# A change to a kernel

A Trainium2 kernel in Tile for eight cores. Each change is traced through the code before it is run; then its result is given, and at the end why.

## The inputs

From the reference program:

~~~python
kernel_name = 'mk_metaformer_d1_conv_nhwc512_r4_652646'
~~~

The reference program's inputs, by name, type and shape, before any split over the cores:

~~~text
x: bfloat16 [1, 32, 128, 128]
L0_conv_z2: bfloat16 [1, 32, 128, 128]
L0_conv_z3: bfloat16 [1, 32, 128, 128]
L0_conv_ln1_w: bfloat16 [32]
L0_conv_ln1_b: bfloat16 [32]
L0_conv_ln2_w: bfloat16 [32]
L0_conv_ln2_b: bfloat16 [32]
L0_conv_ln3_w: bfloat16 [32]
L0_conv_ln3_b: bfloat16 [32]
L0_conv_ln5_w: bfloat16 [32]
L0_conv_ln5_b: bfloat16 [32]
L0_conv_l1_w: bfloat16 [32, 32]
L0_conv_l1_b: bfloat16 [32]
L0_conv_l2_w: bfloat16 [32, 32]
L0_conv_l2_b: bfloat16 [32]
L0_conv_l3_w: bfloat16 [32, 32]
L0_conv_l3_b: bfloat16 [32]
L0_conv_l4_w: bfloat16 [32, 32]
L0_conv_l4_b: bfloat16 [32]
L0_conv_l5_w: bfloat16 [32, 32]
L0_conv_l5_b: bfloat16 [32]
L0_conv_g1_w: bfloat16 [32, 32]
L0_conv_g1_b: bfloat16 [32]
L0_conv_g2_w: bfloat16 [32, 32]
L0_conv_g2_b: bfloat16 [32]
L0_conv_g3_w: bfloat16 [32, 32]
L0_conv_g3_b: bfloat16 [32]
L0_conv_g4_w: bfloat16 [32, 32]
L0_conv_g4_b: bfloat16 [32]
L0_conv_g5_w: bfloat16 [32, 32]
L0_conv_g5_b: bfloat16 [32]
L0_ffn_W_g: bfloat16 [128, 8]
L0_ffn_w1: bfloat16 [8, 128, 512]
L0_ffn_b1: bfloat16 [8, 512]
L0_ffn_w2: bfloat16 [8, 512, 128]
L0_ffn_b2: bfloat16 [8, 128]
~~~

## The kernel

This version passes the check below. Lines that stand in the diff are not repeated here, as marked.

~~~python
# ... lines 1 to 6 stand in the diff
F32 = mybir.dt.float32
# ... lines 8 to 147 stand in the diff
            mv = wk.tile([128, 4, 2], F32, name="mv")
            for g in range(4):
# ... lines 150 to 155 stand in the diff
            S.activation(rx[:], lx[:], A.Exp, scale=-0.5)
# ... lines 157 to 244 stand in the diff
            d5 = wk.tile([128, 4, 128], BF, name="d5")
# ... lines 246 to 252 stand in the diff
            S.activation(l5[:], pv[:, 0:128], A.Ln, bias=e5)
            r5 = wk.tile([128, 128], BF, name="r5")
# ... lines 255 to 273 stand in the diff
                V.bn_stats(st[:, g, :], x1[:, g, :])
            for g in range(4):
                V.bn_aggr(mv[:, g, :], st[:, g, :])
            lx = wk.tile([128, 4], F32, name="lx2")
# ... lines 278 to 296 stand in the diff
                lg = wk.tile([128, 4, 8], F32, name="lg")
                V.tensor_copy(lg[:], pl[:, 0, 0:32].rearrange("p (g e) -> p g e", g=4))
                mx = wk.tile([128, 4, 8], F32, name="mx")
                for g in range(4):
                    V.max(mx[:, g, :], lg[:, g, :])
                sh = wk.tile([128, 4, 8], F32, name="sh")
                V.tensor_sub(sh[:], lg[:], mx[:, :, 0:1].broadcast_to([128, 4, 8]))
                th = wk.tile([128, 4, 8], F32, name="th")
                S.activation(th[:], sh[:], A.Tanh, scale=0.5)
                den = wk.tile([128, 4, 8], F32, name="den")
                V.tensor_scalar(den[:], th[:], -1.0, 1.0, OP.mult, OP.add)
                V.reciprocal(den[:], den[:])
                ex = wk.tile([128, 4, 8], F32, name="ex")
                V.scalar_tensor_tensor(ex[:], th[:], 1.0, den[:], OP.add, OP.mult)
                sm = wk.tile([128, 4], F32, name="sm")
                V.reduce_sum(sm[:], ex[:], axis=AX.X)
                V.reciprocal(sm[:], sm[:])
                V.tensor_tensor(sh[:], lg[:], mx[:, :, 1:2].broadcast_to([128, 4, 8]), OP.is_ge)
                V.tensor_mul(ex[:], ex[:], sh[:])
# ... lines 316 to 327 stand in the diff
            def up(e, h):
                pu = ps.tile([128, 2, 512], F32, name="pu", tag="up", bufs=3)
                for k in range(2):
                    T.matmul(pu[:, k, :], w1[:, e, 2 * h + k, :], t1[:], start=True, stop=True)
                hh = wk.tile([128, 2, 512], BF, name="hh", tag="hh", bufs=6)
# ... lines 333 to 339 stand in the diff
                                 start=(f == 0 and g == 0), stop=(f == 3 and g == 3))
# ... lines 341 to 357 stand in the diff
~~~

## The check

Each version is built for the chip and then run in the instruction-level simulator with its race detector on. The run must end, and the outputs must be finite and agree with the reference within bounds. A version can fail by a data race, a semaphore race, a deadlock, NaN or inf, wrong values, a read of memory that it has not written, or a refusal by the build. The simulator fills memory that was never written with NaN and refuses most reads of bytes that still belong to an earlier tile. Tile gives a tile its slot at its first write; tiles of one tag take their slots in the order in which the code first writes them, while other ready work may be reordered; a deadlock over slots is found when the kernel is built.

## Change 1, to the kernel above

~~~diff
--- before.py
+++ after.py
@@ -1,6 +1,4 @@
 from concourse import mybir
-import concourse.bass as bass
-from concourse.kernels.custom_comms import mesh
 A = mybir.ActivationFunctionType
 OP = mybir.AluOpType
 BF = mybir.dt.bfloat16
@@ -8,140 +6,151 @@
 AX = mybir.AxisListType
 G8 = [list(range(8))]
 ROWS = ("core_a", "core_b", "hbm")
-PROJ = ["l1", "l2", "g1", "g2", "l3", "g3", "l4", "g4", "g5"]
+PROJ = ["l3", "g3", "l4", "g4", "l1", "g1", "l2", "g2", "g5"]
+NORM = [("ln2", 0, 2), ("ln3", 2, 4), ("ln1", 4, 9)]
 def input_shard_spec():
     s = (None, None, ROWS, None)
     return {"x": s, "L0_conv_z2": s, "L0_conv_z3": s}
-def rows_dst(tile):
-    return tile
 def kernel(tc, ins, outs):
     nc = tc.nc
     V, S, T, P = nc.vector, nc.scalar, nc.tensor, nc.gpsimd
     ins = {k: v[:] for k, v in ins.items()}
     C = {k[len("L0_conv_"):]: v for k, v in ins.items() if k.startswith("L0_conv_")}
     out = outs[0][:]
-    with tc.sbuf_pool(name="sb", bufs=1) as sb:
-        raw = {}
-        for k, src in (("z2", C["z2"]), ("z3", C["z3"]), ("x", ins["x"])):
-            t = sb.tile([128, 4, 128], BF, name="raw_" + k)
-            for a in range(4):
-                eng = nc.sync if a % 2 == 0 else nc.scalar
-                eng.dma_start(
-                    out=t[32 * a:32 * a + 32],
-                    in_=src[:, :, 4 * a:4 * a + 4, :].rearrange("o c g j -> (o c) g j"),
-                )
-            raw[k] = t
-        wrep = sb.tile([128, 9, 32], BF, name="wrep")
-        brow = sb.tile([1, 9, 32], BF, name="brow")
-        for m, n in enumerate(PROJ):
-            e = (nc.sync, nc.scalar)[m % 2]
-            e.dma_start(out=wrep[:, m, :], in_=C[n + "_w"].unsqueeze(0).broadcast_to([4, 32, 32]))
-            e.dma_start(out=brow[:, m, :], in_=C[n + "_b"].unsqueeze(0))
-        lnv = sb.tile([128, 8], BF, name="lnv")
-        cols = {}
-        for q, n in enumerate(["ln1_w", "ln1_b", "ln2_w", "ln2_b", "ln3_w", "ln3_b", "g5_b", "l5_b"]):
-            nc.gpsimd.dma_start(out=lnv[:, q:q + 1], in_=C[n].unsqueeze(0).unsqueeze(2).broadcast_to([4, 32, 1]))
-            cols[n] = lnv[:, q:q + 1]
-        w5r = sb.tile([128, 4, 32], BF, name="w5r")
-        nc.gpsimd.dma_start(
-            out=w5r[:], in_=C["l5_w"].rearrange("(r a) d -> r a d", a=4).unsqueeze(1).broadcast_to([8, 16, 4, 32]))
-        ln5w = sb.tile([128, 4], BF, name="ln5w")
-        nc.gpsimd.dma_start(
-            out=ln5w[:], in_=C["ln5_w"].rearrange("(r a) -> r a", a=4).unsqueeze(1).broadcast_to([8, 16, 4]))
-        w5 = sb.tile([32, 32], BF, name="w5")
-        nc.gpsimd.dma_start(out=w5[:], in_=C["l5_w"])
-        ln5b = sb.tile([32, 1], BF, name="ln5b")
-        nc.gpsimd.dma_start(out=ln5b[:], in_=C["ln5_b"].unsqueeze(1))
-        wg = sb.tile([128, 8], BF, name="wg")
-        nc.gpsimd.dma_start(out=wg[:], in_=ins["L0_ffn_W_g"])
-        b1 = sb.tile([1, 8, 512], BF, name="b1")
-        nc.gpsimd.dma_start(out=b1[:], in_=ins["L0_ffn_b1"].unsqueeze(0))
-        b2 = sb.tile([8, 128], BF, name="b2")
-        nc.gpsimd.dma_start(out=b2[:], in_=ins["L0_ffn_b2"])
-        w1r = sb.tile([128, 8, 512], BF, name="w1r")
-        w2 = sb.tile([128, 8, 4, 128], BF, name="w2")
-        for h in range(2):
-            nc.sync.dma_start(out=w1r[:, 4 * h:4 * h + 4], in_=ins["L0_ffn_w1"][4 * h:4 * h + 4].rearrange("e h f -> h e f"))
-        for h in range(2):
-            nc.sync.dma_start(
-                out=w2[:, 4 * h:4 * h + 4],
-                in_=ins["L0_ffn_w2"][4 * h:4 * h + 4].rearrange("e (p c) h -> p e c h", c=4))
-        ones = sb.tile([128, 128], BF, name="ones")
-        P.memset(ones[:], 1.0)
-        ident = sb.tile([128, 128], BF, name="ident")
+    def f2(ap):
+        return ap.rearrange("p a b -> p (a b)")
+    with tc.sbuf_pool(name="sb", bufs=1) as sb, tc.manual_schedule():
+        def tl(name, shape, dt=BF):
+            return sb.tile(shape, dt, name=name)
+        raw = {k: tl("raw_" + k, [128, 4, 128]) for k in ("x", "z2", "z3")}
+        wr_ = tl("wraw", [32, 9, 32])
+        brow = tl("brow", [1, 9, 32])
+        lnw = tl("lnw", [32, 3])
+        lnb = tl("lnb", [32, 3])
+        gb = tl("gb", [128, 2])
+        w5r = tl("w5r", [128, 4, 32])
+        ln5w = tl("ln5w", [128, 4])
+        w5 = tl("w5", [32, 32])
+        ln5b = tl("ln5b", [32, 1])
+        wg = tl("wg", [128, 8])
+        b1 = tl("b1", [1, 8, 512])
+        b2 = tl("b2", [8, 128])
+        w1r = tl("w1r", [128, 8, 512])
+        w2 = tl("w2", [128, 8, 4, 128])
+        p23 = tl("p23", [128, 8, 16, 2, 4])
+        z1 = tl("z1", [128, 8, 16, 2, 4])
+        p23r = tl("p23r", [128, 8, 16, 2, 4])
+        z1r = tl("z1r", [128, 8, 16, 2, 4])
+        zs = tl("zs", [128, 4, 128])
+        zr = tl("zr", [128, 4, 128])
+        ob = tl("ob", [128, 4, 128])
+        full = tl("full", [128, 8, 4, 128])
+        S.preload_act_table_set("natural_log_exp_and_others")
+        for k, src in (("x", ins["x"]), ("z2", C["z2"]), ("z3", C["z3"])):
+            nc.sync.dma_start(out=f2(raw[k][:]), in_=src.rearrange("o c (a g) j -> a (o c) (g j)", a=4))
+        ones = tl("ones", [128, 128])
+        V.memset(ones[:], 1.0)
+        for m, n in enumerate(PROJ[:8]):
+            nc.sync.dma_start(out=wr_[:, m, :], in_=C[n + "_w"])
+        for m, n in enumerate(PROJ[:8]):
+            nc.sync.dma_start(out=brow[:, m, :], in_=C[n + "_b"].unsqueeze(0))
+        nc.sync.dma_start(out=w1r[:], in_=ins["L0_ffn_w1"].rearrange("e h f -> h e f"))
+        nc.sync.dma_start(out=wr_[:, 8, :], in_=C["g5_w"])
+        nc.sync.dma_start(out=w5[:], in_=C["l5_w"])
+        nc.sync.dma_start(out=ln5b[:], in_=C["ln5_b"].unsqueeze(1))
+        nc.sync.dma_start(out=b1[:], in_=ins["L0_ffn_b1"].unsqueeze(0))
+        nc.sync.dma_start(out=w2[:], in_=ins["L0_ffn_w2"].rearrange("e (p c) h -> p e c h", c=4))
+        nc.sync.dma_start(out=wg[:], in_=ins["L0_ffn_W_g"])
+        nc.sync.dma_start(out=b2[:], in_=ins["L0_ffn_b2"])
+        ident = tl("ident", [128, 128])
         P.affine_select(out=ident[:], in_=ones[:], pattern=[[-1, 128]], compare_op=OP.is_equal,
                         fill=0.0, base=0, channel_multiplier=1)
-        bd1 = sb.tile([128, 4, 32], BF, name="bd1")
+        for q, n in enumerate(["ln2", "ln3", "ln1"]):
+            P.dma_start(out=lnw[:, q:q + 1], in_=C[n + "_w"].unsqueeze(1))
+        bd1 = tl("bd1", [128, 4, 32])
         P.affine_select(out=bd1[:], in_=ones[:].rearrange("p (a c) -> p a c", a=4), pattern=[[-32, 4], [0, 32]],
                         compare_op=OP.is_ge, fill=0.0, base=0, channel_multiplier=1)
         P.affine_select(out=bd1[:], in_=bd1[:], pattern=[[32, 4], [0, 32]],
                         compare_op=OP.is_ge, fill=0.0, base=31, channel_multiplier=-1)
-        cen = sb.tile([128, 128], BF, name="cen")
-        V.scalar_tensor_tensor(cen[:], bd1[:].rearrange("p a c -> p (a c)"), -1.0 / 32, ident[:], OP.mult, OP.add)
-        bo32 = sb.tile([128, 128], BF, name="bo32")
-        V.tensor_scalar(bo32[:], bd1[:].rearrange("p a c -> p (a c)"), 1.0 / 32, None, OP.mult)
-        mi = sb.tile([128, 16], F32, name="mi")
-        V.reduce_sum(mi[:], ident[:].rearrange("p (r i) -> p i r", i=16), axis=AX.X)
-        mi32 = sb.tile([128, 8, 16], BF, name="mi32")
-        V.tensor_scalar(mi32[:], mi[:].unsqueeze(1).broadcast_to([128, 8, 16]), 1.0 / 32, None, OP.mult)
-        eps = sb.tile([128, 2], F32, name="eps")
+        for q, n in enumerate(["ln2", "ln3", "ln1"]):
+            P.dma_start(out=lnb[:, q:q + 1], in_=C[n + "_b"].unsqueeze(1))
+        P.dma_start(out=w5r[:], in_=C["l5_w"].rearrange("(r a) d -> r a d", a=4).unsqueeze(1).broadcast_to([8, 16, 4, 32]))
+        P.dma_start(out=ln5w[:], in_=C["ln5_w"].rearrange("(r a) -> r a", a=4).unsqueeze(1).broadcast_to([8, 16, 4]))
+        P.dma_start(out=brow[:, 8, :], in_=C["g5_b"].unsqueeze(0))
+        P.dma_start(out=gb[:, 1:2], in_=C["l5_b"].unsqueeze(0).unsqueeze(2).broadcast_to([4, 32, 1]))
+        eps = tl("eps", [128, 2], F32)
         V.memset(eps[:, 0:1], 1e-5)
         V.memset(eps[:, 1:2], 1e-6)
         e5, e6 = eps[:, 0:1], eps[:, 1:2]
-        wl = sb.tile([128, 9, 32], BF, name="wl")
-        bd = sb.tile([128, 9, 8, 4, 4], BF, name="bd")
-        bg5 = sb.tile([128, 4, 32], BF, name="bg5")
-        cj = sb.tile([1, 9, 32], BF, name="cj")
-        cp = sb.tile([128, 2], F32, name="cp")
-        k5 = sb.tile([128, 4, 16, 32], BF, name="k5")
-        w1 = sb.tile([128, 8, 4, 128], BF, name="w1")
-        wgc = sb.tile([128, 8], BF, name="wgc")
-        p23 = sb.tile([128, 8, 16, 2, 4], BF, name="p23")
-        z1 = sb.tile([128, 8, 16, 2, 4], BF, name="z1")
-        p23r = sb.tile([128, 8, 16, 2, 4], BF, name="p23r")
-        z1r = sb.tile([128, 8, 16, 2, 4], BF, name="z1r")
-        g5 = sb.tile([128, 512], F32, name="g5")
-        zs = sb.tile([128, 4, 128], BF, name="zs")
-        zr = sb.tile([128, 4, 128], BF, name="zr")
-        with tc.psum_pool(name="ps1", bufs=1) as ps, tc.sbuf_pool(name="wk", bufs=1) as wk:
+        bd = tl("bd", [128, 9, 4, 32])
+        P.memset(bd[:], 0.0)
+        t1 = tl("t1", [128, 512])
+        P.memset(t1[:], 1.0)
+        drop = tl("drop", [128, 128])
+        P.memset(drop[:], -1.0)
+        P.affine_select(out=drop[:], in_=drop[:], pattern=[[0, 128]], compare_op=OP.is_ge,
+                        fill=0.0, base=-127, channel_multiplier=1)
+        last = tl("last", [1, 128])
+        P.memset(last[:], 0.0)
+        P.memset(last[:, 127:128], 1.0)
+        cen = tl("cen", [128, 128])
+        V.scalar_tensor_tensor(cen[:], f2(bd1[:]), -1.0 / 32, ident[:], OP.mult, OP.add)
+        cenr = tl("cenr", [32, 4, 32])
+        V.tensor_scalar(cenr[:], ident[0:32, 0:32].unsqueeze(1).broadcast_to([32, 4, 32]), -1.0 / 32, None, OP.add)
+        b4 = tl("b4", [128, 4, 8])
+        V.tensor_scalar(b4[:], bd1[:, :, 0:8], 1.0 / 32, None, OP.mult)
+        b4r = tl("b4r", [128, 4, 32])
+        V.tensor_scalar(b4r[:].rearrange("p g (a b) -> p g a b", a=4),
+                        bd1[:, :, 0:8].unsqueeze(1).broadcast_to([128, 4, 4, 8]), 1.0 / 8, None, OP.mult)
+        selt = tl("selt", [128, 128])
+        mi = tl("mi", [128, 16], F32)
+        mi32 = tl("mi32", [128, 8, 16])
+        cj = tl("cj", [1, 9, 32])
+        cp = tl("cp", [128, 2], F32)
+        k5 = tl("k5", [128, 4, 16, 32])
+        w1 = tl("w1", [128, 8, 4, 128])
+        wgc = tl("wgc", [128, 8])
+        g5 = tl("g5", [128, 512], F32)
+        cc_ = tc.collective(replica_groups=G8, sems=4,
+                            shared_outs=[p23r[:].rearrange("p r i t c -> p r (i t c)"),
+                                         z1r[:].rearrange("p r i t c -> p r (i t c)"),
+                                         f2(zr[:]), full[:].rearrange("p r g j -> p r (g j)")])
+        with cc_ as cc, tc.psum_pool(name="ps1", bufs=1) as ps, tc.sbuf_pool(name="wk", bufs=1) as wk:
             def bank(name):
                 return ps.tile([128, 512], F32, name=name, tag="t", bufs=4)
-            lnof = [(0, 4, "ln1"), (4, 6, "ln2"), (6, 8, "ln3"), (8, 9, "ln1")]
-            for a, b, n in lnof:
-                V.tensor_scalar(wl[:, a:b, :], wrep[:, a:b, :], cols[n + "_w"], None, OP.mult)
-            pw = bank("pw")
-            T.matmul(pw[:, 0:288], cen[:], wl[:].rearrange("p m c -> p (m c)"), start=True, stop=True)
-            pwv = pw[:, 0:288].rearrange("p (m s c) -> p m s c", m=9, c=4)
-            for a in range(4):
-                V.tensor_scalar(bd[:, :, :, a, :], pwv, bd1[:, a, 0:1], None, OP.mult)
-            V.tensor_mul(bg5[:], pw[:, 256:288].unsqueeze(1).broadcast_to([128, 4, 32]), bd1[:])
-            pc = bank("pc")
-            pcv = pc[:, 0:288].rearrange("p (m c) -> p m c", m=9)
-            T.matmul(pc[0:1, 0:288], ones[0:1, 0:1], brow[:].rearrange("p m c -> p (m c)"), start=True, stop=False)
-            for a, b, n in lnof:
-                T.matmul(pcv[0:1, a:b, :], cols[n + "_b"][0:32], wrep[0:32, a:b, :], start=False, stop=(a == 8))
-            S.copy(cj[:], pcv[0:1])
-            pk = bank("pk")
-            wc = wk.tile([32, 2, 4, 32], BF, name="wc")
-            V.tensor_copy(wc[:, 0], wrep[0:32, 8, :].unsqueeze(1).broadcast_to([32, 4, 32]))
-            V.tensor_copy(wc[:, 1], w5[:].unsqueeze(1).broadcast_to([32, 4, 32]))
-            T.matmul(pk[:, 0:1], wc[:, 0].rearrange("p i c -> p (i c)"), cols["ln1_b"][0:32], start=True, stop=False)
-            T.matmul(pk[:, 1:2], wc[:, 1].rearrange("p i c -> p (i c)"), ln5b[:], start=False, stop=True)
-            V.tensor_add(cp[:], pk[:, 0:2], lnv[:, 6:8])
-            V.tensor_scalar(cp[:, 0:1], cp[:, 0:1], 0.5, None, OP.mult)
-            def norm_c(src, n):
+            def warm(n, k):
+                for q in range(k):
+                    T.matmul(n[:, 0:512], ones[:], junk[:], start=True, stop=True)
+            junk = wk.tile([128, 512], BF, name="junk")
+            V.memset(junk[:], 0.0)
+            pj = bank("pj")
+            warm(pj, 4)
+            pst = bank("pst")
+            T.matmul(pst[:, 0:128], f2(b4r[:]), ident[:], start=True, stop=True)
+            V.tensor_copy(selt[:], pst[:, 0:128])
+            def centre(src, n):
                 d = bank("d_" + n)
-                T.matmul(d[:], cen[:], src[:].rearrange("p g j -> p (g j)"), start=True, stop=True)
+                T.matmul(d[:], cen[:], f2(src[:]), start=True, stop=True)
                 sq = wk.tile([128, 4, 128], BF, name="sq_" + n)
-                S.activation(sq[:].rearrange("p g j -> p (g j)"), d[:], A.Square)
+                S.activation(f2(sq[:]), d[:], A.Square)
+                return sq
+            def var(sq, n):
                 v = bank("v_" + n)
-                T.matmul(v[:], bo32[:], sq[:].rearrange("p g j -> p (g j)"), start=True, stop=True)
-                ln = wk.tile([128, 512], F32, name="ln_" + n)
-                S.activation(ln[:], v[:], A.Ln, bias=e5)
-                rs = wk.tile([128, 512], BF, name="rs_" + n)
+                for g in range(4):
+                    T.matmul(v[32 * g:32 * g + 32, 0:128], f2(b4[:]), sq[:, g, :], start=True, stop=True,
+                             tile_position=(0, 32 * g))
+                ln = wk.tile([128, 128], F32, name="ln_" + n)
+                S.activation(ln[:], v[:, 0:128], A.Ln, bias=e5)
+                rs = wk.tile([128, 128], BF, name="rs_" + n)
                 S.activation(rs[:], ln[:], A.Exp, scale=-0.5)
+                return rs
+            def scale(src, rs, n):
+                r = bank("r_" + n)
+                for g in range(4):
+                    T.matmul(r[:, 128 * g:128 * g + 128], selt[32 * g:32 * g + 32, :], rs[32 * g:32 * g + 32, :],
+                             start=(g == 0), stop=(g == 3), tile_position=(32 * g, 0))
                 a = wk.tile([128, 4, 128], BF, name="a_" + n)
-                V.tensor_mul(a[:].rearrange("p g j -> p (g j)"), src[:].rearrange("p g j -> p (g j)"), rs[:])
+                V.tensor_mul(f2(a[:]), f2(src[:]), r[:])
                 return a
             xr = raw["x"]
             st = wk.tile([128, 4, 6], F32, name="st")
@@ -150,6 +159,7 @@
                 V.bn_stats(st[:, g, :], xr[:, g, :])
             for g in range(4):
                 V.bn_aggr(mv[:, g, :], st[:, g, :])
+            s2 = centre(raw["z2"], "z2")
             lx = wk.tile([128, 4], F32, name="lx")
             S.activation(lx[:], mv[:, :, 1], A.Ln, bias=e6)
             rx = wk.tile([128, 4], F32, name="rx")
@@ -157,88 +167,131 @@
             xn = wk.tile([128, 4, 128], BF, name="xn")
             for g in range(4):
                 V.tensor_scalar(xn[:, g, :], xr[:, g, :], mv[:, g, 0:1], rx[:, g:g + 1], OP.subtract, OP.mult)
-            a2 = norm_c(raw["z2"], "z2")
-            a3 = norm_c(raw["z3"], "z3")
-            ax = norm_c(xn, "x")
+            s3 = centre(raw["z3"], "z3")
+            rs2 = var(s2, "z2")
+            sx = centre(xn, "x")
+            rs3 = var(s3, "z3")
+            a2 = scale(raw["z2"], rs2, "z2")
+            rsx = var(sx, "x")
+            wl = wk.tile([32, 9, 32], BF, name="wl")
+            pw = bank("pw")
+            pwv = pw[:, 0:288].rearrange("p (m c) -> p m c", m=9)
+            def fold(a, b):
+                for q, (n, lo, hi) in enumerate(NORM):
+                    l, h = max(a, lo), min(b, hi)
+                    if l < h:
+                        P.tensor_scalar(wl[:, l:h, :], wr_[:, l:h, :], lnw[:, q:q + 1], None, OP.mult)
+                T.matmul(pwv[:, a:b], f2(cenr[:]), wl[:, a:b, :], start=True, stop=True)
+                for g in range(4):
+                    r = slice(32 * g, 32 * g + 32)
+                    if g % 2:
+                        V.tensor_copy(bd[r, a:b, g, :], pwv[r, a:b, :])
+                    else:
+                        S.copy(bd[r, a:b, g, :], pwv[r, a:b, :])
+            fold(0, 8)
+            a3 = scale(raw["z3"], rs3, "z3")
+            ax = scale(xn, rsx, "x")
+            S.preload_act_table_set("exp_and_others")
+            pc = bank("pc")
+            pcv = pc[:, 0:288].rearrange("p (m c) -> p m c", m=9)
+            def const(a, b):
+                T.matmul(pcv[0:1, a:b], ones[0:1, 0:1], brow[:, a:b, :], start=True, stop=False)
+                todo = [(q, max(a, lo), min(b, hi)) for q, (n, lo, hi) in enumerate(NORM) if max(a, lo) < min(b, hi)]
+                for q, l, h in todo:
+                    T.matmul(pcv[0:1, l:h], lnb[:, q:q + 1], wr_[:, l:h, :], start=False, stop=(h == b))
+                S.copy(cj[:, a:b], pcv[0:1, a:b])
+            const(0, 8)
             def project(dst, a, m):
                 for g in range(4):
-                    o = dst.rearrange("p (s i g c) -> p g s i c", s=8, i=4, g=4)[:, g]
-                    T.matmul(o, ones[0:1, :], cj[:, m].rearrange("p (s c) -> p s c", c=4).unsqueeze(2).broadcast_to([1, 8, 4, 4]),
-                             start=(g == 0), stop=False)
-                    T.matmul(o, a[:, g, :], bd[:, m].rearrange("p s i c -> p (s i c)"), start=False, stop=(g == 3))
+                    o = dst.rearrange("p (s i g c) -> p g i s c", s=8, i=4, g=4)[:, g]
+                    T.matmul(o, a[:, g, :], bd[:, m].rearrange("p i c -> p (i c)"), start=(g == 0), stop=False)
+                T.matmul(dst.rearrange("p (s i c) -> p s i c", s=8, c=4), ones[0:1, :],
+                         cj[:, m].rearrange("p (s c) -> p s c", c=4).unsqueeze(2).broadcast_to([1, 8, 16, 4]),
+                         start=False, stop=True)
             def gate(dst, lin, g, name):
                 th = wk.tile([128, 512], F32, name="th_" + name)
                 S.activation(th[:], g, A.Tanh, scale=0.5)
-                V.scalar_tensor_tensor(dst, th[:].rearrange("p (x c) -> p x c", c=4), 1.0,
+                V.scalar_tensor_tensor(dst.rearrange("p s i c -> p (s i) c"), th[:].rearrange("p (x c) -> p x c", c=4), 1.0,
                                        lin.rearrange("p (x c) -> p x c", c=4), OP.add, OP.mult)
-            big = ps.tile([128, 4, 512], F32, name="big23", tag="big")
-            for k, (a, m) in enumerate(((a2, 4), (a3, 6))):
-                project(big[:, 2 * k + 1, :], a, m + 1)
-                project(big[:, 2 * k, :], a, m)
-            for k in range(2):
-                gate(p23[:, :, :, k, :].rearrange("p s i c -> p (s i) c"), big[:, 2 * k, :], big[:, 2 * k + 1, :], "p%d" % k)
-            mesh.tile_mesh_alltoall_device(
-                tc, p23r[:].rearrange("p r i t c -> p r (i t c)"), p23[:].rearrange("p r i t c -> p r (i t c)"),
-                replica_groups=G8)
             bx = ps.tile([128, 4, 512], F32, name="bigx", tag="big")
-            for m in (2, 0, 3, 1):
-                project(bx[:, m, :], ax, m)
-            for k in range(2):
-                gate(z1[:, :, :, k, :].rearrange("p s i c -> p (s i) c"), bx[:, k, :], bx[:, 2 + k, :], "z%d" % k)
-            mesh.tile_mesh_alltoall_device(
-                tc, z1r[:].rearrange("p r i t c -> p r (i t c)"), z1[:].rearrange("p r i t c -> p r (i t c)"),
-                replica_groups=G8)
+            gz = {}
+            for a, m, k in ((ax, 4, "z0"), (ax, 6, "z1"), (a2, 0, "p0"), (a3, 2, "p1")):
+                if k[0] == "z":
+                    q = 2 * int(k[1])
+                    lin, g = bx[:, q, :], bx[:, q + 1, :]
+                else:
+                    g, lin = bank("g_" + k)[:], bank("l_" + k)[:]
+                project(g, a, m + 1)
+                project(lin, a, m)
+                gate((z1 if k[0] == "z" else p23)[:, :, :, int(k[1]), :], lin, g, k)
+                if k[1] == "1":
+                    src, dst, sem = (z1, z1r, cc.sems[0]) if k[0] == "z" else (p23, p23r, cc.sems[1])
+                    so, do = src[:].rearrange("p r i t c -> p r (i t c)"), dst[:].rearrange("p r i t c -> p r (i t c)")
+                    inc = cc.remote_dma_broadcast_einops(do, so, remote_sem=sem, rearrange="R p S f -> S p R f")
+                    cc.wait_inc(sem, inc, acquire=[do])
+            for q in range(1):
+                P.tensor_scalar(wl[:, 8:9, :], wr_[:, 8:9, :], lnw[:, 2:3], None, OP.mult)
+            pw2 = bank("pw2")
+            T.matmul(pw2[:, 0:32], f2(cenr[:]), wl[:, 8, :], start=True, stop=True)
+            bg5 = wk.tile([128, 4, 32], BF, name="bg5")
+            V.tensor_mul(bg5[:], pw2[:, 0:32].unsqueeze(1).broadcast_to([128, 4, 32]), bd1[:])
+            wc = wk.tile([33, 2, 4, 32], BF, name="wc")
+            V.tensor_copy(wc[0:32, 0], wr_[:, 8, :].unsqueeze(1).broadcast_to([32, 4, 32]))
+            V.tensor_copy(wc[0:32, 1], w5[:].unsqueeze(1).broadcast_to([32, 4, 32]))
+            bcp = wk.tile([1, 4, 32], BF, name="bcp")
+            V.tensor_copy(bcp[:], brow[:, 8].unsqueeze(1).broadcast_to([1, 4, 32]))
+            pk = bank("pk")
+            T.matmul(pk[:, 0:1], wc[0:32, 0].rearrange("p i c -> p (i c)"), lnb[:, 2:3], start=True, stop=False)
+            T.matmul(pk[:, 1:2], wc[0:32, 1].rearrange("p i c -> p (i c)"), ln5b[:], start=False, stop=False)
+            T.matmul(pk[:, 0:1], f2(bcp[:]), ones[0:1, 0:1], start=False, stop=True)
+            V.tensor_scalar(cp[:, 0:1], pk[:, 0:1], 0.5, None, OP.mult)
+            V.tensor_add(cp[:, 1:2], pk[:, 1:2], gb[:, 1:2])
             pg = bank("pg")
-            T.matmul(pg[:], bg5[:].rearrange("p i c -> p (i c)"), ax[:].rearrange("p g j -> p (g j)"), start=True, stop=True)
+            T.matmul(pg[:], f2(bg5[:]), f2(ax[:]), start=True, stop=True)
             S.activation(g5[:], pg[:], A.Tanh, scale=0.5, bias=cp[:, 0:1])
-            V.tensor_scalar(g5[:], g5[:], 0.5, 0.5, OP.mult, OP.add)
-            V.tensor_mul(w5r[:], w5r[:], ln5w[:].unsqueeze(2).broadcast_to([128, 4, 32]))
-            miv = mi[:].rearrange("p (i g) -> p g i", i=4)
-            for a in range(4):
-                P.tensor_mul(k5[:, a].rearrange("p (g i) c -> p g i c", g=4),
-                             miv.unsqueeze(3).broadcast_to([128, 4, 4, 32]),
-                             w5r[:, a].unsqueeze(1).unsqueeze(1).broadcast_to([128, 4, 4, 32]))
-            drop = sb.tile([128, 128], BF, name="drop")
-            P.memset(drop[:], -1.0)
-            P.affine_select(out=drop[:], in_=drop[:], pattern=[[0, 128]], compare_op=OP.is_ge,
-                            fill=0.0, base=-127, channel_multiplier=1)
+            S.preload_act_table_set("natural_log_exp_and_others")
             V.tensor_add(drop[:], drop[:], ident[:])
             V.memset(drop[:, 127:128], 0.0)
-            last = sb.tile([1, 128], BF, name="last")
-            V.memset(last[:], 0.0)
-            V.memset(last[:, 127:128], 1.0)
-            for e in range(8):
+            def prep(e, eng):
                 pf = bank("pf")
                 T.matmul(pf[:], drop[:], w1r[:, e, :], start=True, stop=False)
                 T.matmul(pf[:], last[:], b1[:, e, :], start=False, stop=True)
-                if e % 2:
+                if eng is V:
                     V.tensor_copy(w1[:, e], pf[:].rearrange("p (f c) -> p c f", c=4))
                 else:
                     S.copy(w1[:, e], pf[:].rearrange("p (f c) -> p c f", c=4))
-            pwg = bank("pwg")
-            T.matmul(pwg[:, 0:8], drop[:], wg[:], start=True, stop=True)
-            V.tensor_copy(wgc[:], pwg[:, 0:8])
+            V.reduce_sum(mi[:], ident[:].rearrange("p (r i) -> p i r", i=16), axis=AX.X)
+            V.tensor_scalar(mi32[:], mi[:].unsqueeze(1).broadcast_to([128, 8, 16]), 1.0 / 32, None, OP.mult)
+            prep(0, S)
+            prep(1, S)
+            V.tensor_scalar(g5[:], g5[:], 0.5, 0.5, OP.mult, OP.add)
+            V.tensor_mul(w5r[:], w5r[:], ln5w[:].unsqueeze(2).broadcast_to([128, 4, 32]))
+            def k5col(i):
+                V.tensor_scalar(k5[:, :, (i % 4) * 4 + i // 4, :], w5r[:], mi[:, i:i + 1], None, OP.mult)
+            def zc(t, k, c):
+                return t[:, :, :, k, c].rearrange("p r i -> p (r i)")
             ptr = bank("ptr")
             zt = wk.tile([128, 4, 128], BF, name="zt")
             for c in range(4):
-                T.matmul(ptr[:, 128 * c:128 * c + 128], z1r[:, :, :, 0, c].rearrange("p r i -> p (r i)"), ident[:], start=(c == 0), stop=(c == 3))
-            V.tensor_copy(zt[:, 0:2], ptr[:, 0:256].rearrange("p (c s) -> p c s", c=2))
-            S.copy(zt[:, 2:4], ptr[:, 256:512].rearrange("p (c s) -> p c s", c=2))
+                T.matmul(ptr[:, 128 * c:128 * c + 128], zc(z1r, 0, c), ident[:], start=(c == 0), stop=(c == 3))
+            V.tensor_copy(f2(zt[:, 0:2]), ptr[:, 0:256])
+            S.copy(f2(zt[:, 2:4]), ptr[:, 256:512])
             pz = bank("pz")
             for c in range(4):
-                T.matmul(pz[:, 128 * c:128 * c + 128], z1r[:, :, :, 1, c].rearrange("p r i -> p (r i)"), p23r[:, :, :, 1, c].rearrange("p r i -> p (r i)"),
-                         start=(c == 0), stop=False)
+                T.matmul(pz[:, 128 * c:128 * c + 128], zc(z1r, 1, c), zc(p23r, 1, c), start=(c == 0), stop=False)
             for c in range(4):
-                T.matmul(pz[:, 128 * c:128 * c + 128], p23r[:, :, :, 0, c].rearrange("p r i -> p (r i)"), zt[:, c, :], start=False, stop=(c == 3))
-            V.tensor_scalar(zs[:, 0:2], pz[:, 0:256].rearrange("p (c s) -> p c s", c=2), 0.25, None, OP.mult)
-            S.activation(zs[:, 2:4], pz[:, 256:512].rearrange("p (c s) -> p c s", c=2), A.Copy, scale=0.25)
-        mesh.tile_mesh_einops_device(
-            tc, zr[:].rearrange("p c s -> p (c s)"), zs[:].rearrange("p c s -> p (c s)"),
-            rearrange="R (S a) f -> S (R a) f", replica_groups=G8)
-        x1 = sb.tile([128, 4, 128], F32, name="x1")
-        t1 = sb.tile([128, 512], BF, name="t1")
-        with tc.psum_pool(name="ps2", bufs=1) as ps, tc.sbuf_pool(name="wk2", bufs=1) as wk:
-            pm = ps.tile([128, 512], F32, name="pm")
+                T.matmul(pz[:, 128 * c:128 * c + 128], zc(p23r, 0, c), zt[:, c, :], start=False, stop=(c == 3))
+            V.tensor_scalar(f2(zs[:, 0:2]), pz[:, 0:256], 0.25, None, OP.mult)
+            S.activation(f2(zs[:, 2:4]), pz[:, 256:512], A.Copy, scale=0.25)
+            inc = cc.remote_dma_broadcast_einops(f2(zr[:]), f2(zs[:]), remote_sem=cc.sems[2],
+                                                 rearrange="R (S a) f -> S (R a) f")
+            cc.wait_inc(cc.sems[2], inc, acquire=[f2(zr[:])])
+            for i in range(16):
+                k5col(i)
+            prep(2, S)
+            prep(3, S)
+            x1 = tl("x1", [128, 4, 128], F32)
+            pm = bank("pm")
             m128 = mi32[:].rearrange("p r i -> p (r i)")
             for c in range(4):
                 T.matmul(pm[:, 0:128], m128, zr[:, c, :], start=(c == 0), stop=(c == 3))
@@ -246,7 +299,9 @@
             V.tensor_sub(d5[:], zr[:], pm[:, 0:128].unsqueeze(1).broadcast_to([128, 4, 128]))
             sq5 = wk.tile([128, 4, 128], BF, name="sq5")
             V.tensor_mul(sq5[:], d5[:], d5[:])
-            pv = ps.tile([128, 512], F32, name="pv")
+            prep(4, S)
+            prep(5, S)
+            pv = bank("pv")
             for c in range(4):
                 T.matmul(pv[:, 0:128], m128, sq5[:, c, :], start=(c == 0), stop=(c == 3))
             l5 = wk.tile([128, 128], F32, name="l5")
@@ -255,19 +310,23 @@
             S.activation(r5[:], l5[:], A.Exp, scale=-0.5)
             n5 = wk.tile([128, 4, 128], BF, name="n5")
             V.tensor_mul(n5[:], d5[:], r5[:].unsqueeze(1).broadcast_to([128, 4, 128]))
-            p5 = ps.tile([128, 512], F32, name="p5")
+            prep(6, S)
+            p5 = bank("p5")
             for g in range(4):
                 for c in range(4):
-                    T.matmul(p5[:, 128 * g:128 * g + 128], k5[:, c, 4 * g:4 * g + 4, :].rearrange("p i c -> p (i c)"), n5[:, c, :],
-                             start=(c == 0 and g == 0), stop=(c == 3 and g == 3))
+                    T.matmul(p5[:, 128 * g:128 * g + 128], k5[:, c, 4 * g:4 * g + 4, :].rearrange("p i c -> p (i c)"),
+                             n5[:, c, :], start=(c == 0 and g == 0), stop=(c == 3 and g == 3))
             zz = wk.tile([128, 512], F32, name="zz")
             V.scalar_tensor_tensor(zz[:], p5[:], cp[:, 1:2], g5[:], OP.add, OP.mult)
             ez = wk.tile([128, 512], F32, name="ez")
             S.activation(ez[:], zz[:], A.Exp)
+            prep(7, S)
             u = wk.tile([128, 512], F32, name="u")
-            V.scalar_tensor_tensor(u[:], zz[:], 0.0, raw["x"][:].rearrange("p g j -> p (g j)"), OP.max, OP.add)
-            V.tensor_scalar(ez[:], ez[:], 1.0, -1.0, OP.min, OP.add)
-            V.tensor_add(x1[:].rearrange("p g j -> p (g j)"), ez[:], u[:])
+            V.scalar_tensor_tensor(u[:], zz[:], 0.0, f2(raw["x"][:]), OP.max, OP.add)
+            V.tensor_scalar(u[:], u[:], -1.0, None, OP.add)
+            V.scalar_tensor_tensor(f2(x1[:]), ez[:], 1.0, u[:], OP.min, OP.add)
+            pwg = bank("pwg")
+            T.matmul(pwg[:, 0:8], drop[:], wg[:], start=True, stop=True)
             st = wk.tile([128, 4, 6], F32, name="st2")
             mv = wk.tile([128, 4, 2], F32, name="mv2")
             for g in range(4):
@@ -278,19 +337,22 @@
             S.activation(lx[:], mv[:, :, 1], A.Ln, bias=e5)
             rx = wk.tile([128, 4], F32, name="rx2")
             S.activation(rx[:], lx[:], A.Exp, scale=-0.5)
+            S.preload_act_table_set("gelu_and_others")
+            V.tensor_copy(wgc[:], pwg[:, 0:8])
             tn = wk.tile([128, 4, 128], BF, name="tn")
-            pt = ps.tile([128, 512], F32, name="pt")
-            V.memset(t1[:], 1.0)
+            pt = bank("pt")
+            warm(bank("pj2"), 6)
             for g in range(4):
                 V.tensor_scalar(tn[:, g, :], x1[:, g, :], mv[:, g, 0:1], rx[:, g:g + 1], OP.subtract, OP.mult)
                 T.matmul(pt[:, 128 * g:128 * g + 128], tn[:, g, :], ident[:], start=(g == 0), stop=(g == 3))
             V.tensor_copy(t1[0:127, :], pt[0:127, :])
-        acc = sb.tile([128, 4, 128], F32, name="acc")
-        ob = sb.tile([128, 4, 128], BF, name="ob")
-        wr = sb.tile([128, 4, 8], F32, name="wr")
-        with tc.psum_pool(name="ps3", bufs=1) as ps, tc.sbuf_pool(name="wk3", bufs=1) as wk:
+        acc = tl("acc", [128, 4, 128], F32)
+        wr = tl("wr", [128, 4, 8], F32)
+        with tc.psum_pool(name="ps3", bufs=1, reuse_waits="tile") as ps, tc.sbuf_pool(name="wk3", bufs=1) as wk:
+            def dn(name):
+                return ps.tile([128, 4, 128], F32, name=name, tag="dn", bufs=2)
             def router():
-                pl = ps.tile([128, 4, 128], F32, name="pl", tag="dn", bufs=2)
+                pl = dn("pl")
                 for g in range(4):
                     T.matmul(pl[:, 0, 8 * g:8 * g + 8], t1[:, 128 * g:128 * g + 128], wgc[:],
                              start=(g == 0), stop=(g == 3))
@@ -316,12 +378,14 @@
                 V.tensor_mul(wr[:], ex[:], sm[:].unsqueeze(2).broadcast_to([128, 4, 8]))
                 wb = wk.tile([128, 4, 8], BF, name="wb")
                 V.tensor_copy(wb[:], wr[:])
-                pt = ps.tile([128, 4, 128], F32, name="pwt", tag="dn", bufs=2)
+                return wb
+            def b2part(wb):
+                pt = dn("pwt")
                 for g in range(4):
                     T.matmul(pt[0:8, g, :], wb[:, g, :], ident[:], start=(g == 0), stop=(g == 3))
                 wt = wk.tile([8, 4, 128], BF, name="wt")
                 V.tensor_copy(wt[:], pt[0:8])
-                pb = ps.tile([128, 4, 128], F32, name="pb", tag="dn", bufs=2)
+                pb = dn("pb")
                 for g in range(4):
                     T.matmul(pb[:, g, :], wt[:, g, :], b2[:], start=(g == 0), stop=(g == 3))
                 V.tensor_add(acc[:], x1[:], pb[:])
@@ -333,7 +397,7 @@
                 S.activation(hh[:], pu[:], A.Gelu)
                 return hh
             def down(e, hs):
-                pd = ps.tile([128, 4, 128], F32, name="pd", tag="dn", bufs=2)
+                pd = dn("pd")
                 for f in range(4):
                     for g in range(4):
                         T.matmul(pd[:, g, :], hs[f // 2][:, f % 2, 128 * g:128 * g + 128], w2[:, e, f, :],
@@ -341,17 +405,22 @@
                 for g in range(4):
                     V.scalar_tensor_tensor((ob if e == 7 else acc)[:, g, :], pd[:, g, :], wr[:, g, e:e + 1],
                                            acc[:, g, :], OP.mult, OP.add)
-            prev = [up(0, 0), up(0, 1)]
-            router()
+            hs = {}
+            hs[0] = [up(0, 0)]
+            wb = router()
+            hs[0].append(up(0, 1))
+            hs[1] = [up(1, 0)]
+            b2part(wb)
             for e in range(8):
-                nxt = [up(e + 1, 0), up(e + 1, 1)] if e < 7 else None
-                down(e, prev)
-                prev = nxt
-        full = sb.tile([128, 8, 4, 128], BF, name="full")
-        mesh.tile_mesh_allgather_device(
-            tc, full[:].rearrange("p r g j -> p r (g j)"), ob[:].rearrange("p g j -> p (g j)"),
-            "R p f -> S p R f", replica_groups=G8)
+                if e > 0 and e < 7:
+                    hs[e + 1] = [up(e + 1, 0)]
+                down_e = hs[e]
+                if e < 7:
+                    hs[e + 1].append(up(e + 1, 1))
+                down(e, down_e)
+        fo = full[:].rearrange("p r g j -> p r (g j)")
+        inc = cc.remote_dma_broadcast_einops(fo, f2(ob[:]), remote_sem=cc.sems[3], repeat="R p f -> S p R f")
+        cc.wait_inc(cc.sems[3], inc, acquire=[fo])
         ov = out.rearrange("o c (r a g) j -> a (o c) r (g j)", r=8, a=4)
         for a in range(4):
-            (nc.sync, nc.scalar)[a % 2].dma_start(
-                out=ov[a], in_=full[32 * a:32 * a + 32].rearrange("p r g j -> p r (g j)"))
+            nc.sync.dma_start(out=ov[a], in_=full[32 * a:32 * a + 32].rearrange("p r g j -> p r (g j)"))
~~~

### Trace

1. The hunks in order.
 - Imports: `bass` and `mesh` go. `PROJ` is reordered and `NORM` added.
 - Loads: `raw`, `wraw`, `brow`, `lnw`, `lnb` and the weights are loaded anew, mostly on `nc.sync`, under `tc.manual_schedule()`.
 - Constants: `cenr`, `b4`, `b4r`, `selt`; `bd` becomes [128,9,4,32]; `drop`, `last` and `t1` are filled early on P.
 - A `tc.collective` with `sems=4` replaces the four mesh calls.
 - `norm_c` splits into `centre`, `var`, `scale`, with `tile_position` on matmuls into tag "t" (4 banks).
 - `project`, `gate`, `fold`, `const`, `k5col` and `prep` are rewritten; pool `ps2` folds into `ps1`.
 - In `ps3`, `dn`, a split router and a new expert order. The last send uses `cc.sems[3]`.

2. Does the new order of `PROJ` still pair weight, norm and input? The indices are l3=0, g3=1, l4=2, g4=3, l1=4, g1=5, l2=6, g2=7, g5=8. `NORM` gives ln2 to 0..1, ln3 to 2..3 and ln1 to 4..8, and the `lnw` columns are loaded as ln2, ln3, ln1. The first gate trip is `(ax, 4, "z0")`: gate m=5 is g1 and lin m=4 is l1. The last is `(a3, 2, "p1")`: g4 and l4. The old code paired l1 with g1 as `bx` 0 and 2. The pairing agrees.

3. Is the folded weight the same? `cenr` is [32,4,32] holding ident minus 1/32, so its product with `wl` is the centred weight, replicated on four 32-row groups. The copies put group g into `bd[r, a:b, g, :]`; `P.memset(bd[:], 0.0)` fills the rest. P reads only SBUF (`wr_`, `lnw`) in `fold`, while V and S read `pw`. All operands are legal for their memories.

4. Do the columns of `project` cover the bank? For g, output columns are 64s+16i+4g+c over 4·8·4 = 128 columns; four trips give 512. `start=(g == 0)` clears the bank's bits, and trips 1 to 3 land on clear bits and overwrite. The constant matmul has shape [8,16,4], 512 columns, start False, and adds once. `cj[m]` at 4s+c matches the weight column. The values are right.

5. Are `pk` and `pc` sound? In `pk`, column 0 starts, column 1 overwrites on clear bits, and the third matmul adds g5_b to column 0. `cp` column 0 then takes 0.5 of it, and column 1 adds `gb[:, 1:2]`, which P loads. In `const(0, 8)` the brow product starts the row and three ln products add. `gb[:, 0:1]` is never read.

6. Can tag "t" deadlock under program order? First writes run pj, pst, d_z2, d_z3, v_z2, d_x, v_z3, r_z2, v_x, pw, r_z3, r_x, pc, g_p0, l_p0, g_p1, l_p1, pw2, pk, pg, pf0, pf1, ptr, pz, pf2, pf3, pm, pf4, pf5, pv, pf6, p5, pf7, pwg, pj2, pt. The fifth, v_z2, takes pj's slot, whose last access is the warm run. pw needs d_x, squared already. l_p1 needs pc, copied already. pf6 needs pm, read by the `d5` subtraction before `prep(4)`. pt needs p5, read for `zz`. Every reuse points backwards in program order, so no cycle follows.

7. The expert loop: `hs[0]` has two entries and `hs[1]` one before the loop; e=0 appends `up(1,1)`; e=3 creates `hs[4]` and appends its second half; e=6 does `hs[7]`; e=7 only runs down. Four `hh` tiles are live at most against 6. PSUM is 3·2 + 2 = 8 banks, and `ps1` is 4 + 4 = 8.

8. Does `var` share a bank safely? The four matmuls write `v[32 * g:32 * g + 32, 0:128]` at `tile_position=(0, 32 * g)`: K=128, M=32, one column tile each, disjoint quadrants of one bank. The Trainium skill's PSUM page says different column tiles may access one bank at the same time on disjoint partitions. Each start clears only its own quadrant. This closes.

9. Does `scale` share a bank safely? The lines are `T.matmul(r[:, 128 * g:128 * g + 128], selt[32 * g:32 * g + 32, :], rs[32 * g:32 * g + 32, :], ... tile_position=(32 * g, 0))`. For g=0 the rows are 0..31 and the output is all 128 partitions, columns 0..127. For g=1 the rows are 32..63, all partitions, columns 128..255. For g=3 the rows are 96..127, columns 384..511. `r` is a single bank [128,512] F32. These are four row tiles writing one bank in all four quadrants.

10. Does anything order them? The arithmetic is fine: `selt` row (g,a,b) is 1/8 over group a, so eight equal rows sum to rs. No line stands between the four calls: no wait, no reader, no change of tile. All sit on the tensor queue. The PSUM page of the Trainium skill states that different row tiles cannot access the same bank at once and that software must synchronise them, and that writes from different row tiles of one tiling mode into one bank and quadrant raise a collision. The tensor-engine page says matmuls on distinct row groups run concurrently, about 4 ns apart, while a 128-column stream lasts over 50 ns. They therefore overlap. Queue order does not close this. It occurs three times, for z2, z3 and x.

11. The sends: `z1r`, `p23r`, `zr` and `full` each have their own semaphore 0..3, are listed in `shared_outs`, and are acquired by `wait_inc` before their readers. The last send follows the end of the `with cc_` block; what that exit does to `cc.sems[3]` is not printed, so it stays open and carries little weight.

12. `k5col`: i=5 writes position 1·4+1, group 1 and i' 1, as the old view of `mi` did; i=15 writes 15. `t1` row 127 stays 1.0 from P, and `drop` and `last` fold b1 as before. Space growth is small.

13. Weighing: the algebra, slots and initialisation hold. The unclosed access is the row-tiled writing of one PSUM bank in `scale`, met early and on every run, provided the check models concurrent row tiles. A second, weaker doubt is the send after the collective's block. The forecast is a PSUM bank conflict between tensor writes, with real room for a pass if the detector takes the tensor queue as ordered.

Verdict before the run: it fails with a data race (chance of passing: 45 in 100).

### Result

The version failed with a data race.

~~~text
concourse.bass_interp.WorkerRaceCondition: Worker process crashed during simulation: 1 (exit code 1), 2 (exit code 1), 3 (exit code 1), 4 (exit code 1), 5 (exit code 1), 6 (exit code 1), 7 (exit code 1), 8 (exit code 1)
Worker 1 raised bass_rust.PsumBankConflict: PSUM bank conflict (core 0): PE WRITE(r_z2_267) and the earlier PE WRITE(r_z2_267) both use PSUM bank 1, partitions 0-31, and nothing orders them: the earlier instruction is PE instruction #34 and engine PE is only synchronized with PE instructions through #22. PSUM collision: two Tensor Engine matmuls from different row tiles (stationary operands at SBUF partitions 0 and 32, tiling mode 32x128) write the same PSUM bank quadrant (partitions 0-127 and 0-127) without ordering. The PE array runs different row tiles of one tiling mode concurrently; on tr [cut]
Prior Instruction I-268 :  PE Matmult wait:S[Activation_88]>=6 out=[dt.float32@r_z2_267_set:[[512, 128], [1, 128]]] in=[dt.bfloat16@rs_z2_252_set:[[128, 32], [1, 128]], dt.bfloat16@selt_190_set:[[128, 32], [1, 128]]] start_tensor_calc=True stop_tensor_calc=False tile_size=(32, 128) tile_position=(0, 0) ldweights=False  layer=timed_kernel
Current Instruction I-269 :  PE Matmult out=[dt.float32@r_z2_267_set+128:[[512, 128], [1, 128]]] in=[dt.bfloat16@rs_z2_252_set+4096:[[128, 32], [1, 128]], dt.bfloat16@selt_190_set+4096:[[128, 32], [1, 128]]] start_tensor_calc=False stop_tensor_calc=False tile_size=(32, 128) tile_position=(32, 0) ldweights=False  layer=timed_kernel
Prior Instruction Traceback:
File "kernel.py", line 174, in kernel
a2 = scale(raw["z2"], rs2, "z2")
File "kernel.py", line 150, in scale
T.matmul(r[:, 128 * g:128 * g + 128], selt[32 * g:32 * g + 32, :], rs[32 * g:32 * g + 32, :],
~~~

## Trying a fix

Steps 9 and 10 found it: the message's r_z2, I-268 at tile_position (0, 0) and I-269 at (32, 0), are g=0 and g=1 of `scale`. The repair must put all four in one full row tile, with `selt` masked per group. The message is cut.

~~~diff
--- before.py
+++ after.py
@@ -103,5 +103,5 @@
         V.tensor_scalar(b4r[:].rearrange("p g (a b) -> p g a b", a=4),
                         bd1[:, :, 0:8].unsqueeze(1).broadcast_to([128, 4, 4, 8]), 1.0 / 8, None, OP.mult)
-        selt = tl("selt", [128, 128])
+        selt = tl("selt", [128, 4, 128])
         mi = tl("mi", [128, 16], F32)
         mi32 = tl("mi32", [128, 8, 16])
@@ -128,5 +128,6 @@
             pst = bank("pst")
             T.matmul(pst[:, 0:128], f2(b4r[:]), ident[:], start=True, stop=True)
-            V.tensor_copy(selt[:], pst[:, 0:128])
+            V.tensor_mul(selt[:], pst[:, 0:128].unsqueeze(1).broadcast_to([128, 4, 128]),
+                         bd1[:, :, 0:1].broadcast_to([128, 4, 128]))
             def centre(src, n):
                 d = bank("d_" + n)
@@ -148,6 +149,6 @@
                 r = bank("r_" + n)
                 for g in range(4):
-                    T.matmul(r[:, 128 * g:128 * g + 128], selt[32 * g:32 * g + 32, :], rs[32 * g:32 * g + 32, :],
-                             start=(g == 0), stop=(g == 3), tile_position=(32 * g, 0))
+                    T.matmul(r[:, 128 * g:128 * g + 128], selt[:, g, :], rs[:],
+                             start=(g == 0), stop=(g == 3))
                 a = wk.tile([128, 4, 128], BF, name="a_" + n)
                 V.tensor_mul(f2(a[:]), f2(src[:]), r[:])
~~~

Each matmul now contracts all 128 rows, so no two row tiles meet in the bank of `r`. `bd1[k, g, 0]` is 1 only for rows of group g, so the sums keep their values, and `rs` is written in full. `selt` grows by 768 bytes per partition; no bank is added. The run stopped early, so a later fault may still show, above all the send on `cc.sems[3]` after the `with cc_` block. Chance of passing: 77 in 100.

The patched version passed the check.

The run confirms the cure in the simulator only, not on a chip: with `selt[:, g, :]` and `rs[:]` every matmul in `scale` spans all 128 rows, so the conflict is gone for z2, z3 and x, with no added wait. It gives up the 32-row tiling in `scale` and costs 768 bytes per partition; the column tiles in `var` stay. One full row tile was not the only possible repair, although the try says it must be: a PSUM bank of its own for each row tile, or an ordering between the row tiles, also meets the rule. The send on `cc.sems[3]` after the `with cc_` block passed unchanged.

## Why change 1 failed

The deciding rule, in the message and on the Trainium skill's PSUM page, is that different row tiles of one tiling mode may not write one bank and quadrant at the same time, and queue order does not separate them. Before the change `norm_c` multiplied by the full `bo32[:]`, one 128-row contraction per bank, so it split nothing into row tiles.

A chip would be harmed too: that page measured error 1004 for such writes at four or more fp32 columns, and these have 128.

The trace in hindsight. The forecast was right. Steps 9 and 10 decided it, and they hold.

The result settles step 13's doubt whether the detector takes the tensor queue as ordered: for writes from different row tiles of one tiling mode to one bank and quadrant it does not. Step 11 left the send after the collective's block open; the patch leaves that send unchanged and the patched version passed, so the check accepts it.

To carry over. When a change puts matmuls on different row tiles, check that no two of them write the same PSUM bank and 32-partition quadrant unless something orders them; disjoint columns and tensor-queue order do not suffice. A PSUM bank for each row tile is the simple way.
